# A change to a kernel

A Trainium2 kernel in raw Bass for eight cores. Each change is traced through the code before it is run; then its result is given, and at the end why.

## The inputs

From the reference program:

~~~python
kernel_name = 'mk_macaron_d1_jaxref_1024_7c04f3'
~~~

The reference program's inputs, by name, type and shape, before any split over the cores:

~~~text
L0_attn_x: float32 [16, 2048, 1024]
L0_attn_Wq: float32 [1024, 1024]
L0_attn_Wk: float32 [1024, 1024]
L0_attn_Wv: float32 [1024, 1024]
L0_attn_Wproj: float32 [1024, 1024]
L0_attn_lq1: float32 [64]
L0_attn_lk1: float32 [64]
L0_attn_lq2: float32 [64]
L0_attn_lk2: float32 [64]
L0_ffn_Wq: float32 [1024, 1024]
L0_ffn_bq: float32 [1024]
L0_ffn_Wk: float32 [1024, 1024]
L0_ffn_bk: float32 [1024]
L0_ffn_Wv: float32 [1024, 1024]
L0_ffn_bv: float32 [1024]
L0_ffn_Wr: float32 [1024, 16]
L0_ffn_br: float32 [16]
L0_ffn_Wo: float32 [256, 1024]
L0_ffn_bo: float32 [1024]
~~~

## The kernel

This version passes the check below. Parts that the changes do not touch are left out, as marked.

~~~python
import itertools
import math
import numpy as np
import ml_dtypes
import concourse.bass as bass
import concourse.mybir as mybir
from concourse.bass_utils import run_bass_kernel_spmd
F32 = mybir.dt.float32
BF16 = mybir.dt.bfloat16
U32 = mybir.dt.uint32
AF = mybir.ActivationFunctionType
ALU = mybir.AluOpType
AX = mybir.AxisListType
S = 2048
D = 1024
NT = 16
# ... lines 17 to 19 left out
NH = 8
FK = 4
FDH = 64
# ... lines 23 to 25 left out
LAMBDA_INIT = 0.8 - 0.6 * math.exp(-0.3 * 4)
# ... lines 27 to 49 left out
class Order:
    def __init__(self):
        self.count = {}
        self.at = None
    def on(self, sem):
        self.count[sem.name] = self.count.get(sem.name, 0) + 1
        self.at = (sem, self.count[sem.name])
        return sem, 1
class Mem:
    def __init__(self, nc):
# ... lines 60 to 76 left out
        sbuf = lambda n, s, d: nc.alloc_sbuf_tensor(n, list(s), d).ap()
# ... lines 78 to 88 left out
        self.wo = sbuf("wo", [128, 2048], BF16)
        self.pt = sbuf("pt", [128, 2048], BF16)
        self.zstrip = sbuf("zstrip", [128, NT * 256], BF16)
        self.zmom = sbuf("zmom", [128, 2 * NT * 6 + 64 + 32], F32)
        self.qkrstd = self.zmom[:, 256:288]
        self.stats = sbuf("stats", [128, 304], F32)
        self.rowbuf = sbuf("rowbuf", [128, 16], F32)
        self.cosb_bf = sbuf("cosb_bf", [128, NT * 32], BF16)
        self.sinb_bf = sbuf("sinb_bf", [128, NT * 32], BF16)
# ... lines 98 to 107 stand in the diff
        self.pwide = [ps[:, i * 1024:(i + 1) * 1024] for i in range(4)]
        self.psc = self.pwide[1:4]
        self.lneps_col = self.c32[:, 0:1]
        self.rmseps_col = self.c32[:, 1:2]
        self.neglam_col = self.c32[:, 2:3]
        self.lnomli_col = self.c32[:, 3:4]
        self.pcol = self.c32[:, 4:5]
        self.mr_col = self.c32[:, 5:6]
        self.ones16 = self.c32[:, 16:32]
        st = self.stats
        self.ln_mr, self.ln_lv, self.ln_r = (st[:, c0:c0 + 16] for c0 in (104, 120, 288))
        self.ln_bn = [st[:, 80:92], st[:, 92:104]]
        self.ln_mv = st[:, 32:64]
        mv = self.ln_mv.rearrange("p (t s) -> p t s", s=2)
        self.ln_mu, self.ln_var = mv[:, :, 0], mv[:, :, 1]
        vs = self.vstrips.bitcast(F32)
        self.acc = (self.scr2, vs[:, 0:1024])
        col = lambda a, n=1: self.sm[:, a:a + n]
# ... lines 126 to 143 stand in the diff
        self.qsel = self.qk_strm[:, 0:4096]
        self.ksel = self.qk_strm[:, 4096:8192]
        self.v_rows = (self.vprod, self.vprod2)
        self.ln_slots = (self.vprod2[:, 0:D], self.vprod[:, 0:D])
        self.ln_first_slots = [self.qk_strm[:, i * D:(i + 1) * D] for i in range(8)]
        scr12 = self.scr12.bitcast(BF16)
        self.p_ffn = ([scr12[:, i * 1024:(i + 1) * 1024] for i in range(4)] + [self.pt[:, 0:1024], self.pt[:, 1024:2048]],
# ... lines 151 to 156 stand in the diff
        self.z_turned = [self.qk_strm[:, 6144 + i * 1024:7168 + i * 1024] for i in range(2)]
        self.p_core = [scr12[:, i * 1024:(i + 1) * 1024] for i in range(4)] + [
            self.qk_strm[:, 4096 + i * 1024:5120 + i * 1024] for i in range(2)]
# ... lines 160 to 169 left out
        self.d_wr = a("d_wr")
# ... lines 171 to 182 left out
        self.dve = a("dve")
        self.act = a("act")
        self.pool = a("pool")
# ... lines 186 to 191 stand in the diff
            self.route[n] = a("r_" + n)
        self.wpair = a("wpair")
        self.fq, self.fq_ev, self.vinit, self.fv, self.fv_ev = a("fq"), a("fq_ev"), a("vinit"), a("fv"), a("fv_ev")
        self.fs, self.fe, self.fa, self.ff, self.fo, self.fr = a("fs"), a("fe"), a("fa"), a("ff"), a("fo"), a("fr")
        self.ap, self.ap_copy, self.ap_sq, self.ap_ms, self.ap_rs = a("ap"), a("ap_copy"), a("ap_sq"), a("ap_ms"), a("ap_rs")
        self.ap_norm, self.ap_cos, self.ap_sin, self.ap_rope = a("ap_norm"), a("ap_cos"), a("ap_sin"), a("ap_rope")
        self.wv = a("wv")
        self.av, self.av_ones, self.av_ev = a("av"), a("av_ones"), a("av_ev")
        self.cs, self.ce, self.cm, self.ca, self.cf = a("cs"), a("ce"), a("cm"), a("ca"), a("cf")
        self.c_rec, self.c_t1, self.c_bn, self.c_norm = a("c_rec"), a("c_t1"), a("c_bn"), a("c_norm")
        self.cz_var, self.cz_rs = a("cz_var"), a("cz_rs")
# ... lines 203 to 208 left out
    def ln2_turned(self, tt):
        if tt >= 9:
            return self.reg_a.rearrange("p (c t) -> p c t", c=NC)[:, :, tt * 128:(tt + 1) * 128]
        at = self.pt[:, (tt - 7) * 1024:(tt - 6) * 1024] if tt >= 7 else self.values(NT - 1 - tt)[:, 0:1024]
        return at.rearrange("p (c t) -> p c t", c=NC)
    def ln_input(self, L, i):
        tt = ln_tile(L, i)
        return self.x_early[tt - EARLY_FROM] if L == 3 and tt >= EARLY_FROM else self.x_tile(tt)
    def x_tile(self, tt):
        return self.x_res[:, tt * D:(tt + 1) * D]
GROUP = 4
FFN_BLOCKS = [(hp, qt, kt) for qt in range(NT) for hp in range(2) for kt in range(NT)]
# ... lines 221 to 233 stand in the diff
    if d == 0:
        return b + 1
# ... lines 236 to 243 stand in the diff
    return blocks[n * GROUP:(n + 1) * GROUP]
CORE_RING = [("scores", 0), ("scores", 1), ("scores", 2)]
for _n in range(0, CORE_GROUPS, 2):
    CORE_RING += [("scores", _m) for _m in (_n + 3, _n + 4) if _m < CORE_GROUPS]
    CORE_RING += [("out", quarter_before(_i)) for _m in (_n - 1, _n) for _i in tiles_from(_m)
                  if quarter_before(_i) is not None]
CORE_RING += [("out", quarter_before(_i)) for _i in tiles_from(CORE_GROUPS - 1) if quarter_before(_i) is not None]
LATE_QUARTERS = range(sum(kind == "out" for kind, _ in CORE_RING), QUARTERS)
# ... lines 252 to 265 left out
def rstd_count(L, tt):
    return sum(len(g) for g in LN_GROUPS[:L]) + sum(lo <= tt for lo, hi in LN_GROUPS[L])
# ... lines 268 to 277 left out
def ln_tile(L, i):
    if L % 3 == 2:
        return QT_ORDER[i]
    return NEXT_ORDER[i] if L == 3 else i
def pe_program(t, k):
    for b in range(NB):
        pe_router(t, k, 2 * b)
        pe_ffn(t, k, b, 0)
        pe_attn_qkv(t, k, b)
# ... lines 287 to 296 stand in the diff
            rstd = k.ln_r[:, tt:tt + 1].broadcast_to([128, 16])
            for half in range(2):
# ... lines 299 to 306 stand in the diff
        i.then_inc(k.s_mean, 1)
    t.wait_ge(k.s_mr, R + 1)
    t.matmul(small[0:16, 0:1], k.ones16, k.mr_col, start=True, stop=True).then_inc(k.s_mean, 1)
# ... lines 310 to 323 stand in the diff
        return k.ln2_turned(lo)[:, ch, :]
    if lo >= 9:
        return k.reg_a[:, ch * S + lo * 128:ch * S + hi * 128]
    return k.big_b.rearrange("p (t c) -> p t c", t=NT)[:, NT - hi:NT - lo, ch * 128:(ch + 1) * 128][:, ::-1, :]
def pe_ffn_qkv(t, k, f, L):
    second = f % 2
    for u, (w, hp, qb) in enumerate(itertools.product(range(2), range(2), range(4))):
        if qb == 0:
            t.wait_ge(k.wpair, 4 * f + 2 * w + hp + 1)
# ... lines 333 to 349 left out
        if u == 6:
# ... lines 351 to 354 left out
            i.then_inc(k.route["bias"], 1)
# ... lines 356 to 368 left out
    for tt in range(NT):
# ... lines 370 to 388 left out
def pe_ffn_out(t, k, f, i):
# ... lines 390 to 392 left out
    for half in range(2):
        cols = slice(half * 512, (half + 1) * 512)
# ... lines 395 to 398 left out
def pe_ffn_attn(t, k, f):
    n0 = FFN_GROUPS * f
    def scores(n):
# ... lines 402 to 404 left out
        for j, hi in itertools.product(range(GROUP), range(2)):
            hp, qt, kt = blocks[j]
# ... lines 407 to 414 left out
        for j, (hp, qt, kt) in enumerate(group_blocks(FFN_BLOCKS, n)):
# ... lines 416 to 446 left out
    f, L = 2 * b, 3 * b + 1
# ... lines 448 to 459 left out
        tt, w = u // 3, u % 3
# ... lines 461 to 478 left out
def core_released(t, k, b, at):
# ... lines 480 to 483 left out
    t.wait_ge(*((k.ce, CORE_GROUPS * b + n + 1) if kind == "scores" else (k.ar, QUARTERS * b + n + 1)))
def pe_attn_out(t, k, b, e):
    o, quarter = e // 4, e % 4
# ... lines 487 to 495 left out
def pe_attn_core(t, k, b):
    n0 = CORE_GROUPS * b
    def scores(n):
        pw = core_buffer(k, "scores", n)
        core_released(t, k, b, CORE_AT["scores", n])
        for j, (m, kt) in enumerate(group_blocks(CORE_BLOCKS, n)):
            d, p, side = CORE_TILES[m]
# ... lines 503 to 514 left out
    def attend(n):
        t.wait_ge(k.ce, n0 + n + 1)
        for j, (m, kt) in enumerate(group_blocks(CORE_BLOCKS, n)):
            d, p, side = CORE_TILES[m]
            last = kt == QT_PAIRS[d][side]
            if kt == 0:
# ... lines 521 to 523 left out
                if 128 * b + m >= 2:
                    t.wait_ge(k.cf, 128 * b + m - 1)
# ... lines 526 to 538 left out
    for n in range(0, CORE_GROUPS, 2):
# ... lines 540 to 542 left out
        for m in (n - 1, n):
            if m >= 0:
# ... lines 545 to 558 stand in the diff
        (k.rows[:, 192:256], w["lk2"][None, :].broadcast_to([128, 64])),
    ]:
# ... lines 561 to 563 left out
def act_program(s, k):
    c = Order()
    act_setup(s, k)
    for b in range(NB):
# ... lines 568 to 570 left out
                act_rstd(s, k, c, 0, (tt, tt + 1))
        act_router(s, k, c, 2 * b)
# ... lines 573 to 579 stand in the diff
        act_attn_core(s, k, c, b)
        act_router(s, k, c, 2 * b + 1)
# ... lines 582 to 584 left out
def act_rstd_log(s, k, c, L, group):
    lo, hi = group
    s.activation(out=k.ln_lv[:, lo:hi], in_=k.ln_var[:, lo:hi], func=AF.Ln, bias=k.lneps_col)._wait_ge(
        k.s_var, 16 * L + hi).then_inc(*c.on(k.s_log))
def act_rstd_exp(s, k, c, L, group):
    lo, hi = group
    s.activation(out=k.ln_r[:, lo:hi], in_=k.ln_lv[:, lo:hi], func=AF.Exp, scale=-0.5)._wait_ge(
        k.s_log, rstd_count(L, lo)).then_inc(*c.on(k.s_rstd))
# ... lines 593 to 595 left out
def act_router(s, k, c, R):
    r = k.route
    s.activation(out=k.r_junk, in_=k.r_row, func=AF.Exp, bias=k.r_nmx, accum_out=k.r_z)._wait_ge(
        r["nmx"], R + 1).then_inc(*c.on(k.act))
    s.activation(out=k.r_ec, in_=k.r_l, func=AF.Exp, bias=k.r_nmx).then_inc(*c.on(r["soft"]))
    s.activation(out=k.r_ge, in_=k.r_ds, func=AF.Exp)._wait_ge(r["ds"], R + 1).then_inc(*c.on(r["ge"]))
def act_ffn_weights(s, k, c, f):
    for w, hp in itertools.product(range(2), range(2)):
        c0 = (4 * w + 2 * hp) * 512
        s.copy(k.pair_weights(w, hp).rearrange("p (c s d) -> p s c d", c=NC, s=2),
               k.wsel[:, c0:c0 + 1024].rearrange("p (s c d) -> p s c d", s=2, c=NC))._wait_ge(
                   k.d_sel[2 * w + hp], 32 * (f + 1)).then_inc(*c.on(k.wpair))
def act_ffn_values(s, k, c, f):
    for tt in range(NT):
        s.copy(k.vstrips.rearrange("p (h t c) -> p h t c", h=FK, t=NT)[:, :, tt, 0:64],
               k.pb[tt % 4][:, 0:256].rearrange("p (h c) -> p h c", h=FK))._wait_ge(
                   k.fv, 16 * f + tt + 1).then_inc(*c.on(k.fv_ev))
def act_ffn_attn(s, k, c, f):
    b, ci = f // 2, f % 2
    L = 3 * b + 1 + 2 * ci
    groups = LN_GROUPS[L] if L < 3 * NB else []
    first = 8 * 1 + 4 if ci else 8 * 3 + 2
    log_at = {8 * (hi - 1) + first: (lo, hi) for lo, hi in groups if hi < NT and (ci or hi - lo == 2)}
    for n in range(FFN_GROUPS):
        s.activation(out=k.p_ffn[ci][n % 6], in_=ffn_buffer(k, "scores", n), func=AF.Exp, scale=0.125)._wait_ge(
# ... lines 621 to 628 left out
    for lo, hi in groups:
# ... lines 630 to 634 left out
def act_attn_qkv(s, k, c, b):
    sq = (k.scr, k.scr2)
    for tt in range(NT):
        for w in range(2):
# ... lines 639 to 645 left out
            s.activation(out=sq[w][:, 0:D], in_=pw, func=AF.Square).then_inc(*c.on(k.ap_sq))
# ... lines 647 to 655 left out
        s.copy(k.v_rows[tt % 2].rearrange("p (h c) -> p h c", h=NH)[:, :, 0:128],
               k.pwide[(3 * tt + 2) % 4].rearrange("p (h c) -> p h c", h=NH))._wait_ge(k.av, n + 1).then_inc(*c.on(k.av_ev))
    act_qk_rstd(s, k, c, 16 * b + NT - 1)
def act_qk_rstd(s, k, c, n):
    st = k.stats
    if n >= 1:
        s.wait_ge(k.ap_norm, 2 * n)
# ... lines 663 to 678 stand in the diff
        s.activation(out=k.p_core[n % 6], in_=core_buffer(k, "scores", n), func=AF.Exp, scale=0.125)._wait_ge(
# ... lines 680 to 691 stand in the diff
    c = Order()
    dve_setup(v, k, c)
# ... lines 694 to 705 left out
def dve_setup(v, k, c):
    for ap, val in [
        (k.ones_row_f32, 1.0), (k.ones16, 1.0), (k.lneps_col, LN_EPS), (k.rmseps_col, RMS_EPS),
        (k.lnomli_col, math.log(ONE_MINUS_LI)),
    ]:
# ... lines 711 to 722 stand in the diff
    n = 16 * L + tt
    bn = k.ln_bn[tt % 2]
    x = k.ln_input(L, tt)
# ... lines 726 to 729 left out
    v.bn_aggr(k.ln_mv[:, 2 * tt:2 * tt + 2], bn)._wait_ge(*c.at).then_inc(k.s_var, 1)
def dve_ln_apply(v, k, c, L, tt):
    n = 16 * L + tt
    one = slice(tt, tt + 1)
    if L == 0 and tt >= 8:
        v.wait_ge(*ln_landed(k, 0, tt - 8))
    if n >= 18:
        v.wait_ge(*(ln_landed(k, L, tt - 2) if tt >= 2 else ln_landed(k, L - 1, tt + 14)))
# ... lines 738 to 748 stand in the diff
    small = k.pb[5]
    wrT = k.r_wrT[R % 2]
    L = 3 * (R // 2) + 2 * (R % 2)
# ... lines 752 to 768 stand in the diff
    v.tensor_reduce(k.r_nmx, row, axis=AX.X, op=ALU.max, negate=True)._wait_ge(*c.at).then_inc(*c.on(r["nmx"]))
    v.scalar_tensor_tensor(k.r_junk2, row, k.r_l, k.r_one[:, 0:16], ALU.is_gt, ALU.mult,
                           accum_out=k.r_gt).then_inc(*c.on(k.dve))
    v.scalar_tensor_tensor(k.r_diag, row, k.r_l, k.r_lt, ALU.is_equal, ALU.mult, accum_out=k.r_eq).then_inc(*c.on(k.dve))
    v.tensor_add(k.r_rank, k.r_gt, k.r_eq)._wait_ge(*c.at).then_inc(*c.on(k.dve))
    v.tensor_scalar(k.r_hot, k.r_ranks, k.r_rank, None, ALU.is_equal)._wait_ge(*c.at).then_inc(*c.on(r["hot"]))
    v.tensor_scalar(k.r_sel, k.r_rank, float(FK), None, ALU.is_lt).then_inc(*c.on(k.dve))
    v.reciprocal(k.r_rz, k.r_z)._wait_ge(r["soft"], R + 1).then_inc(*c.on(k.dve))
# ... lines 777 to 793 stand in the diff
        if i == 0:
            v.wait_ge(k.route["bias"], f + 1)
        if f == 2 and i >= EARLY_FROM:
            v.wait_ge(k.d_x[i], 32)
        v.scalar_tensor_tensor(k.x_tile(i), k.pwide[3], 0.5, k.x_tile(i), ALU.mult, ALU.add).then_inc(*c.on(k.xb))
    v.memset(k.vstrips.rearrange("p (a c) -> p a c", c=65)[:, :, 64:65], 1.0).then_inc(*c.on(k.vinit))
    for u, (w, hp, qb) in enumerate(itertools.product(range(2), range(2), range(4))):
        v.tensor_scalar((k.qsel, k.ksel)[w][:, hp * S + qb * 512:hp * S + (qb + 1) * 512], k.pb[u % 4],
                        k.bias_col[:, 2 * w + hp:2 * w + hp + 1], k.gate_col[:, hp:hp + 1],
                        ALU.add, ALU.mult)._wait_ge(k.fq, 16 * f + u + 1).then_inc(*c.on(k.fq_ev))
        if u == 3:
            v.wait_ge(k.d_bo, 16 * (f + 1))
            v.tensor_tensor(k.bo_row[f % 2], k.pwide[3][0:1, :], k.bo_row[f % 2], ALU.add)._wait_ge(
# ... lines 807 to 813 left out
def dve_ffn_attn(v, k, c, f):
    b, ci = f // 2, f % 2
    def fixup(i):
# ... lines 817 to 820 left out
        v.tensor_mul(rd[:, 4:8], rd[:, 0:4], k.gate_row)._wait_ge(*c.at).then_inc(*c.on(k.dve))
        if z_uses(f, i) > 1:
            v.wait_ge(k.d_zf[i % 3], 16 * (z_uses(f, i) - 1))
        v.tensor_tensor(k.z_ring[i % 3].rearrange("p (a d) -> p a d", d=64), ob[:, :, 0:64],
                        rd[:, 4:8][:, :, None].broadcast_to([128, 4, 64]), ALU.mult)._wait_ge(
                            *c.at).then_inc(*c.on(k.ff))
    def add_output(i):
        x = k.x_tile(i)
        v.scalar_tensor_tensor(x, ffn_buffer(k, "out", i), 0.5, x, ALU.mult, ALU.add)._wait_ge(
            k.fo, 16 * f + i + 1).then_inc(*c.on(k.fr))
    def norm_after(i):
        L = 3 * b + 1
# ... lines 833 to 837 left out
        tt = NEXT_ORDER[j]
# ... lines 839 to 846 left out
    def centre_values(ch):
        strip = k.wv_strip.rearrange("p (h d) -> p h d", h=NH)
        v.reduce_sum(k.wv_mean, strip, axis=AX.X)._wait_ge(k.d_wv, 16 * (8 * b + ch + 1)).then_inc(*c.on(k.dve))
        v.tensor_scalar(k.wv_mean, k.wv_mean, -1.0 / 128, None, ALU.mult)._wait_ge(*c.at).then_inc(*c.on(k.dve))
        v.tensor_tensor(k.wselg[:, ch * D:(ch + 1) * D].rearrange("p (h d) -> p h d", h=NH), strip,
                        k.wv_mean[:, :, None].broadcast_to([128, NH, 128]), ALU.add)._wait_ge(*c.at).then_inc(*c.on(k.wv))
# ... lines 853 to 879 left out
def dve_attn_qkv(v, k, c, b):
    st = k.stats
# ... lines 882 to 886 left out
    for tt in range(NT):
        for w in range(2):
# ... lines 889 to 891 left out
            v.reduce_sum(st[:, 152 + 16 * w:168 + 16 * w], heads((k.scr, k.scr2)[w][:, 0:D]), axis=AX.X)._wait_ge(
# ... lines 893 to 895 left out
        if n:
            v.wait_ge(k.ap_rope, n)
        for w in range(2):
            v.tensor_tensor(heads(temps[w]), heads(qkv_f32(k, tt, w)),
                            k.qkrstd[:, 16 * w:16 * w + 16][:, :, None].broadcast_to([128, 16, 64]),
                            ALU.mult)._wait_ge(k.ap_copy, n + w + 1).then_inc(*c.on(k.ap_norm))
        if tt == 0:
# ... lines 903 to 906 left out
            for vr in k.v_rows:
                v.memset(vr.rearrange("p (h c) -> p h c", h=NH)[:, :, 128:129], 1.0).then_inc(*c.on(k.av_ones))
        cosb = k.cosb_bf[:, tt * 32:(tt + 1) * 32][:, None, None, :].broadcast_to(wide)
        sinb = k.sinb_bf[:, tt * 32:(tt + 1) * 32][:, None, None, :].broadcast_to(wide)
        for w in range(2):
            v.tensor_tensor(halves(temps[2 + w]), halves(temps[w]), cosb, ALU.mult)._wait_ge(
                k.ap_norm, n + w + 1).then_inc(*c.on(k.ap_cos))
            v.tensor_tensor(halves(temps[4 + w]), halves(temps[w])[:, :, ::-1, :], sinb, ALU.mult).then_inc(*c.on(k.ap_sin))
        for w in range(2):
# ... lines 916 to 920 left out
            v.tensor_tensor(out[:, :, 0, :], halves(temps[2 + w])[:, :, 0, :], halves(temps[4 + w])[:, :, 0, :],
                            ALU.add)._wait_ge(k.ap_sin, n + w + 1).then_inc(*c.on(k.dve))
            v.tensor_tensor(out[:, :, 1, :], halves(temps[2 + w])[:, :, 1, :], halves(temps[4 + w])[:, :, 1, :],
                            ALU.subtract).then_inc(*c.on(k.ap_rope))
def dve_attn_core(v, k, c, b):
    st, zm = k.stats, k.zmom
    L, R = 3 * b + 2, 2 * b + 1
    def z_head(i):
        d, p, side = CORE_TILES[i]
        return k.z_tiles[2 * (d % 2) + side][:, p * 128:(p + 1) * 128]
    def fixup(i):
        m = 128 * b + i
        d, p, side = CORE_TILES[i]
# ... lines 934 to 940 stand in the diff
            v.wait_ge(k.d_zT[side], 16 * (8 * b + d - 1))
        if i == 0:
            for slot in range(4):
                v.wait_ge(k.d_qk[slot], 128 * (b + 1))
        v.scalar_tensor_tensor(z_head(i), ob[:, 0:128], rd[:, 0:1], o2, ALU.mult, ALU.add)._wait_ge(
            k.c_t1, m + 1).then_inc(*c.on(k.cf))
    def statistics(i):
# ... lines 948 to 965 stand in the diff
    def add_quarter(e):
        x = k.x_tile(QT_ORDER[e // 4])[:, (e % 4) * 256:(e % 4 + 1) * 256]
        v.tensor_tensor(x, core_buffer(k, "out", e)[:, 0:256], x, ALU.add)._wait_ge(
            k.ao, QUARTERS * b + e + 1).then_inc(*c.on(k.ar))
    def norm_stats(o):
        v.wait_ge(k.ar, QUARTERS * b + 4 * o + 4)
        dve_ln_stats(v, k, c, L, o)
    def norm(o):
        if o == 0:
# ... lines 975 to 987 stand in the diff
            norm_stats(2 * (d - 2) + 1)
        if p == 4 and d >= 1:
            normalise(d - 1, 1)
        if p in (5, 6) and d >= 2:
# ... lines 992 to 1017 stand in the diff
    for tt in range(NT):
        g.dma_start(out=k.x_tile(tt), in_=xv[0, tt]).then_inc(k.d_x[tt], 16)
# ... lines 1020 to 1030 left out
def pool_exchange(g, k, b):
    yv = k.y_io.rearrange("(b t p) f -> b t p f", b=NB, p=128)
    xv = k.x_io.rearrange("(b t p) f -> b t p f", b=NB, p=128)
    for tt in range(NT):
        g.dma_start(out=yv[b, tt], in_=k.x_tile(tt))._wait_ge(
            k.fr, 16 * (2 * b + 1) + tt + 1).then_inc(k.d_y[tt], 16)
        if b + 1 < NB and tt < EARLY_FROM:
            g.wait_ge(k.d_y[tt], 16 * (b + 1))
            g.dma_start(out=k.x_tile(tt), in_=xv[b + 1, tt]).then_inc(k.d_x[tt], 16)
# ... lines 1040 to 1042 left out
    for tt in range(EARLY_FROM, NT):
        g.dma_start(out=k.x_early[tt - EARLY_FROM], in_=xv[b + 1, tt]).then_inc(k.d_early[tt - EARLY_FROM], 16)
def pool_late(g, k, b):
    xv = k.x_io.rearrange("(b t p) f -> b t p f", b=NB, p=128)
    for tt in range(EARLY_FROM, NT):
        g.wait_ge(k.d_y[tt], 16 * b)
        g.dma_start(out=k.x_tile(tt), in_=xv[b, tt]).then_inc(k.d_x[tt], 16)
# ... lines 1050 to 1052 left out
def pool_ffn(g, k, b, ci):
    f = 2 * b + ci
    w = k.wts
    slot = [k.big_b[:, i * NC * D:(i + 1) * NC * D] for i in range(2)]
# ... lines 1057 to 1062 stand in the diff
        load_wo()
    g.wait_ge(k.route["rows"], f + 1)
    for i, name in enumerate(("ffn_wq", "ffn_wk", "ffn_wv")):
        if f == 2 and i == 2:
            load_wo()
        for h in range(FK):
            g.indirect_dma_start(out=k.wsel[:, (4 * i + h) * 512:(4 * i + h + 1) * 512], out_offset=None, in_=w[name][:, :],
                                 in_offset=bass.IndirectOffsetOnAxis(ap=k.sel_rows[:, h:h + 1], axis=0)).then_inc(
# ... lines 1071 to 1073 left out
    if ci == 0:
        strips = [(c, name) for c in range(NC) for name in ("attn_wqT", "attn_wkT", "attn_wvT")]
        g.wait_ge(k.fv, 16 * (f + 1))
        for i, (ch, name) in enumerate(strips):
# ... lines 1078 to 1080 left out
            if i % 3 < 2:
                g.dma_start(out=slot[i % 3][:, ch * D:(ch + 1) * D], in_=src).then_inc(k.d_aw[i % 3], 16)
            else:
# ... lines 1084 to 1089 stand in the diff
        for j in range(2):
            g.wait_ge(k.d_v[j], 16 * (8 * b + (hi + 1 - j) // 2))
        g.dma_start(out=k.big_b.rearrange("p (t c) -> p t c", c=V_COLS)[:, lo:hi, 0:NH * 129], in_=vt[:, lo:hi, :]).then_inc(
# ... lines 1093 to 1098 left out
    for n in range(CORE_GROUPS):
# ... lines 1100 to 1103 left out
        for j, (i, kt) in enumerate(group_blocks(CORE_BLOCKS, n)):
            d, p, side = CORE_TILES[i]
            if kt == QT_PAIRS[d][side]:
# ... lines 1107 to 1112 stand in the diff
    for b in range(NB):
        sp_ffn_first(q, k, b)
        sp_attn(q, k, b)
# ... lines 1116 to 1119 left out
    for tt in range(NT):
        q.wait_ge(k.d_y[tt], 16 * NB)
def load_router_weights(q, k, second):
    q.dma_start(out=k.r_wrT[second], in_=k.wts["ffn_wrT"][:, :]).then_inc(k.d_wr, 16)
# ... lines 1124 to 1143 left out
    for tt in range(NT - 3, NT):
# ... lines 1145 to 1152 left out
        for tt in range(NT - 3, NT):
            turn_normed(q, k, 3 * b + 3, tt)
def sp_attn(q, k, b):
# ... lines 1156 to 1160 left out
    def turn_z(d, side):
        if d:
            q.wait_ge(k.ao, QUARTERS * b + 4 * (2 * d - 2 + side) + 4)
        elif b:
            q.wait_ge(k.ao, QUARTERS * b)
        q.dma_start_transpose(k.z_turned[side].rearrange("p (c t) -> p c t", c=NC),
                              k.z_tiles[2 * (d % 2) + side])._wait_ge(
                                  k.c_norm, 2 * (8 * b + d) + side + 1).then_inc(k.d_zT[side], 16)
    for tt in range(NT):
        slot = (2 * tt) % 4
        q.dma_start(out=k.qhat_d.rearrange("(t p) f -> t p f", p=128)[tt],
                    in_=k.zstrip[:, slot * 1024:(slot + 1) * 1024])._wait_ge(
                        k.ap_rope, 32 * b + 2 * tt + 1).then_inc(k.d_qk[slot], 16)
# ... lines 1174 to 1256 left out
~~~

## The check

Each version is built for the chip and then run in the instruction-level simulator with its race detector on. The run must end, and the outputs must be finite and agree with the reference within bounds. A version can fail by a data race, a semaphore race, a deadlock, NaN or inf, wrong values, a read of memory that it has not written, or a refusal by the build. The simulator fills memory that was never written with NaN and refuses most reads of bytes that still belong to an earlier tile.

## Change 1, to the kernel above

~~~diff
--- before.py
+++ after.py
@@ -98,10 +98,10 @@
         self.tri_bf = sbuf("tri_bf", [128, 128], BF16)
         self.c32 = sbuf("c32", [128, 32], F32)
         self.ones_row_f32 = sbuf("ones_row_f32", [1, 128], F32)
-        self.sm = sbuf("sm", [16, 576], F32)
+        self.sm = sbuf("sm", [16, 832], F32)
         self.sel_rows = sbuf("sel_rows", [128, 4], U32)
         self.gbv = sbuf("gbv", [128, 2], BF16)
-        self.rows = sbuf("rows", [128, 392], F32)
+        self.rows = sbuf("rows", [128, 264], F32)
         self.zst = sbuf("zst", [128, 268], F32)
         ps = nc.alloc_psum_tensor("ps", [128, 4096], F32).ap()
         self.pb = [ps[:, i * 512:(i + 1) * 512] for i in range(8)]
@@ -126,18 +126,18 @@
         self.r_lt, self.r_id, self.r_ranks, self.r_one, self.r_h128 = (
             col(0, 16), col(16, 16), col(32, 4), col(36, 128), col(164, 128))
         self.r_br = col(292)
-        self.r_bias = [col(296 + 64 * i, 64) for i in range(3)]
+        self.r_bias = [col(296, 128), col(576, 128), col(704, 128)]
         (self.r_l1, self.r_l2, self.r_l, self.r_nmx, self.r_gt, self.r_eq, self.r_rank, self.r_sel, self.r_z, self.r_rz,
          self.r_ec, self.r_ds, self.r_ge, self.r_rg, self.r_gate, self.r_nws) = (col(488 + i) for i in range(16))
         self.r_hot, self.r_hotg = col(504, 4), col(508, 4)
         self.r_junk, self.r_junk2, self.r_diag, self.r_row = (col(512 + 16 * i, 16) for i in range(4))
+        self.r_l1b, self.r_l12 = col(293), col(294)
         zf = self.zstrip.bitcast(F32)
         self.r_wrT = (self.scr[0:16, :], vs[0:16, 1024:2048])
         self.r_prod = zf[0:16, 0:1024]
-        self.r_hotb = zf[0:16, 1024:1792]
-        self.r_hotgb = zf[0:16, 1792:2048]
         self.bo_row = (self.reg_a.bitcast(F32)[0:1, 4096:5120], self.big_b.bitcast(F32)[0:1, 0:1024])
-        self.gate_col, self.gate_row, self.bias_col = self.rowbuf[:, 0:2], self.rowbuf[:, 2:6], self.rowbuf[:, 6:12]
+        self.cols8, self.gate_row = self.rowbuf[:, 0:8], self.rowbuf[:, 8:12]
+        self.gate_col, self.bias_col = self.cols8[:, 0:2], self.cols8[:, 2:8]
         self.wsel = self.wselg[:, 0:6144]
         self.z_ring = [self.zstrip[:, i * 256:(i + 1) * 256] for i in range(3)]
         self.zt_ring = [self.zstrip[:, 768 + i * 256:1024 + i * 256] for i in range(3)]
@@ -151,6 +151,7 @@
                       [self.reg_a[:, i * 1024:(i + 1) * 1024] for i in range(6)])
         self.q_turned = [self.qk_strm[:, i * 1024:(i + 1) * 1024] for i in range(4)] + [
             self.wo[:, i * 1024:(i + 1) * 1024] for i in range(2)]
+        self.mean_tmp = [self.wo.bitcast(F32)[:, i * 256:(i + 1) * 256] for i in range(2)]
         self.z_tiles = [self.zstrip[:, i * 1024:(i + 1) * 1024] for i in range(4)]
         self.wv_strip = zf[:, 1024:2048]
         self.wv_mean = self.zst[:, 260:268]
@@ -186,6 +187,7 @@
         self.lneps, self.lam_dot, self.lam_exp = a("lneps"), a("lam_dot"), a("lam_exp")
         self.xb, self.s_var, self.s_log, self.s_rstd = a("xb"), a("s_var"), a("s_log"), a("s_rstd")
         self.s_out, self.s_acc, self.s_mr, self.s_mean = a("s_out"), a("s_acc"), a("s_mr"), a("s_mean")
+        self.s_beside, self.s_half = a("s_beside"), a("s_half")
         self.route = {}
         for n in ("diag", "row", "nmx", "soft", "hot", "idx", "rows", "ds", "ge", "sum", "hotg", "hotb", "cols", "gb",
                   "gbv", "crow", "crow_ev", "bias"):
@@ -221,13 +223,19 @@
 FFN_GROUPS = len(FFN_BLOCKS) // GROUP
 QT_PAIRS = [(7, 8)] + [(15 - i, i) for i in range(7)]
 QT_ORDER = [qt for two in QT_PAIRS for qt in two]
-CORE_TILES = [(d, p, side) for d in range(NH) for p in range(NH) for side in range(2)]
+CORE_TILES = [(d, p, side) for d in range(NH - 1) for p in range(NH) for side in range(2)] + [
+    (NH - 1, p, side) for side in range(2) for p in range(NH)]
 CORE_BLOCKS = [(i, kt) for i, (d, p, side) in enumerate(CORE_TILES) for kt in range(QT_PAIRS[d][side] + 1)]
 CORE_GROUPS = len(CORE_BLOCKS) // GROUP
 PAIR_GROUPS = CORE_GROUPS // NH
 VALUE_LOADS = [(0, 0), (0, 3), (0, 7), (1, 12)]
 QUARTERS = 4 * NT
 OUT_LAG = 12
+LAST = 16 * (NH - 1)
+LAST_QUARTERS = dict(zip((0, 2, 4, 5, 6, 7, 8, 9, 10, 11, 12, 13), range(8 * (NH - 1) - OUT_LAG, QUARTERS - 8)))
+MEANS_BESIDE = 12
+LAST_PIECES = {s: [j] for j, s in enumerate((1, 3, 5, 7, 8, 11, 12, 13, 14), 8 * (NH - 3) - 5)}
+LAST_PIECES[15] = list(range(8 * (NH - 3) + 4, 4 * MEANS_BESIDE))
 def q_slot(d, side):
     return 2 * (d % 2) + side if d else 4 + side
 def q_uses(b, d):
@@ -236,8 +244,18 @@
     return 4 * b + d // 2 + 1 if d % 2 else 3 * b + d // 2
 def quarter_before(i):
     d, p, side = CORE_TILES[i]
+    if d == NH - 1:
+        return LAST_QUARTERS.get(i - LAST)
     e = NH * d + p - OUT_LAG
     return e if side == 0 and e >= 0 else None
+def moments_count(b, d, side):
+    return (NH + 1) * b + d + 1 + (d == NH - 1 and side == 1)
+def mean_pieces(i):
+    d, p, side = CORE_TILES[i]
+    if d == NH - 1:
+        return LAST_PIECES.get(i - LAST, [])
+    j = 8 * (d - 2) + p - 5
+    return [j] if side and j >= 0 else []
 def tiles_from(n):
     return [i for i, kt in group_blocks(CORE_BLOCKS, n) if kt == 0] if n >= 0 else []
 def group_blocks(blocks, n):
@@ -287,10 +305,20 @@
         pe_attn_core(t, k, b)
         pe_router(t, k, 2 * b + 1)
         pe_ffn(t, k, b, 1)
+def pe_means(t, k, R, lo, hi):
+    L = 3 * (R // 2) + 2
+    for o in range(lo, hi):
+        t.wait_ge(k.s_rstd, rstd_count(L, o))
+        rstd = k.ln_r[:, o:o + 1].broadcast_to([128, 16])
+        for half in range(2):
+            i = t.matmul(k.pb[half][0:16, 0:512], rstd, k.x_tile(QT_ORDER[o])[:, half * 512:(half + 1) * 512],
+                         start=False, stop=(o == NT - 1))
+            if o == NT - 1:
+                i.then_inc((k.s_half, k.s_mean)[half], 1)
 def pe_router(t, k, R):
     r = k.route
     small = k.pb[5]
-    one16, one128, one1 = k.r_one[:, 0:16], k.r_one, k.r_one[:, 0:1]
+    one16, one128 = k.r_one[:, 0:16], k.r_one
     if R == 0:
         for tt in range(NT):
             t.wait_ge(k.s_rstd, tt + 1)
@@ -299,8 +327,8 @@
                 i = t.matmul(k.pb[6 + half][0:16, 0:512], rstd, k.x_tile(tt)[:, half * 512:(half + 1) * 512],
                              start=(tt == 0), stop=(tt == NT - 1))
         i.then_inc(k.s_mean, 1)
-    else:
-        t.wait_ge(k.s_acc, 16 * R)
+    elif R % 2 == 0:
+        t.wait_ge(k.s_acc, 16)
         for half in range(2):
             i = t.matmul(k.pb[6 + half][0:16, 0:512], k.ones16, k.acc[R % 2][:, half * 512:(half + 1) * 512],
                          start=True, stop=True)
@@ -310,14 +338,10 @@
     t.matmul(small[0:16, 16:32], one16, k.r_diag, start=True, stop=True)._wait_ge(r["diag"], R + 1).then_inc(r["row"], 1)
     t.matmul(k.pb[4][:, 0:4], k.r_h128, k.r_hot, start=True, stop=True)._wait_ge(r["hot"], R + 1).then_inc(r["idx"], 1)
     t.matmul(small[0:16, 32:33], one16, k.r_ge, start=True, stop=True)._wait_ge(r["ge"], R + 1).then_inc(r["sum"], 1)
-    t.wait_ge(r["hotg"], R + 1)
-    for hp in range(2):
-        t.matmul(small[:, 72 + hp:73 + hp], k.r_hotgb[:, 128 * hp:128 * hp + 128], one1, start=True, stop=True)
-    t.matmul(small[:, 74:78], one128, k.r_hotg, start=True, stop=True)
-    t.wait_ge(r["hotb"], R + 1)
-    for i in range(6):
-        m = t.matmul(small[:, 78 + i:79 + i], k.r_hotb[:, 128 * i:128 * i + 128], one1, start=True, stop=True)
-    m.then_inc(r["cols"], 1)
+    cols = k.pb[6]
+    for i in range(3):
+        t.matmul(cols[:, 4 + 4 * i:8 + 4 * i], k.r_bias[i], k.r_hot, start=True, stop=True)
+    t.matmul(cols[:, 0:4], one128, k.r_hotg, start=True, stop=True)._wait_ge(r["hotg"], R + 1).then_inc(r["cols"], 1)
 LN2_RUNS = [[(0, 4)], [(4, 7), (7, 8)], [(8, 9), (9, 12)], [(12, 16)]]
 def ln2_run(k, ch, lo, hi):
     if hi - lo == 1:
@@ -545,14 +569,24 @@
                 attend(m)
     attend(CORE_GROUPS - 1)
     for e in LATE_QUARTERS:
+        if e == QUARTERS - 4:
+            t.wait_ge(k.cf, 128 * (b + 1))
+            t.wait_ge(k.s_beside, 4 * MEANS_BESIDE * (b + 1))
+            for half in range(2):
+                t.matmul(k.pb[half][0:16, 0:512], k.ones16, k.acc[1][:, half * 512:(half + 1) * 512],
+                         start=True, stop=False)
+            pe_means(t, k, 2 * b + 1, MEANS_BESIDE, NT - 2)
         pe_attn_out(t, k, b, e)
+    pe_means(t, k, 2 * b + 1, NT - 2, NT)
 SETUP_LOADS = 11
 def act_setup(s, k):
     w, cst = k.wts, k.cst
     for dst, src in [
         (k.tri_bf, cst["tri_bf"][:, :]), (k.sm[:, 0:292], cst["router"][:, :]), (k.pcol, cst["pcol"][:, :]),
-        (k.r_br, w["ffn_br"][:, :]), (k.r_bias[0], w["ffn_bq"][:, :]), (k.r_bias[1], w["ffn_bk"][:, :]),
-        (k.r_bias[2], w["ffn_bv"][:, :]),
+        (k.r_br, w["ffn_br"][:, :]),
+        (k.r_bias[0].rearrange("p (a d) -> p a d", a=2), w["ffn_bq"][:, None, :].broadcast_to([16, 2, FDH])),
+        (k.r_bias[1].rearrange("p (a d) -> p a d", a=2), w["ffn_bk"][:, None, :].broadcast_to([16, 2, FDH])),
+        (k.r_bias[2].rearrange("p (a d) -> p a d", a=2), w["ffn_bv"][:, None, :].broadcast_to([16, 2, FDH])),
         (k.rows[:, 0:64], w["lq1"][None, :].broadcast_to([128, 64])),
         (k.rows[:, 64:128], w["lk1"][None, :].broadcast_to([128, 64])),
         (k.rows[:, 128:192], w["lq2"][None, :].broadcast_to([128, 64])),
@@ -573,7 +607,7 @@
         act_ffn_weights(s, k, c, 2 * b)
         act_ffn_values(s, k, c, 2 * b)
         if b == 0:
-            s.activation(out=k.rows[:, 386:388], in_=k.rows[:, 384:386], func=AF.Exp)._wait_ge(
+            s.activation(out=k.rows[:, 258:260], in_=k.rows[:, 256:258], func=AF.Exp)._wait_ge(
                 k.lam_dot, 1).then_inc(*c.on(k.lam_exp))
         act_ffn_attn(s, k, c, 2 * b)
         act_attn_qkv(s, k, c, b)
@@ -663,16 +697,19 @@
     s.activation(out=st[:, 256:288], in_=st[:, 152:184], func=AF.Ln, bias=k.rmseps_col, scale=1.0 / HD)._wait_ge(
         k.ap_ms, 2 * n + 2).then_inc(*c.on(k.act))
     s.activation(out=k.qkrstd, in_=st[:, 256:288], func=AF.Exp, scale=-0.5)._wait_ge(*c.at).then_inc(*c.on(k.ap_rs))
+def moments_of(a, d, side):
+    return a.rearrange("p (h s) -> p h s", s=2)[:, :, side] if d == NH - 1 else a
 def act_attn_core(s, k, c, b):
     st = k.stats
     L = 3 * b + 2
-    def rstd(d):
+    def rstd(d, side):
+        cols = lambda a: moments_of(a, d, side)
         if 8 * b + d:
             s.wait_ge(k.c_norm, 2 * (8 * b + d))
-        s.activation(out=st[:, 136:152], in_=k.zmom[:, 208:224], func=AF.Ln, bias=k.lneps_col, scale=1.0 / 128)._wait_ge(
-            k.cz_var, 8 * b + d + 1).then_inc(*c.on(k.act))
-        s.activation(out=st[:, 224:240], in_=st[:, 136:152], func=AF.Exp, scale=-0.5, bias=k.lnomli_col)._wait_ge(
-            *c.at).then_inc(*c.on(k.cz_rs))
+        s.activation(out=cols(st[:, 136:152]), in_=cols(k.zmom[:, 208:224]), func=AF.Ln, bias=k.lneps_col,
+                     scale=1.0 / 128)._wait_ge(k.cz_var, moments_count(b, d, side)).then_inc(*c.on(k.act))
+        s.activation(out=cols(st[:, 224:240]), in_=cols(st[:, 136:152]), func=AF.Exp, scale=-0.5,
+                     bias=k.lnomli_col)._wait_ge(*c.at).then_inc(*c.on(k.cz_rs))
     for n in range(CORE_GROUPS):
         if n == 4:
             s.wait_ge(k.ap_norm, 32 * (b + 1))
@@ -680,12 +717,15 @@
             k.cs, CORE_GROUPS * b + n + 1).then_inc(*c.on(k.ce))
         d, at = n // PAIR_GROUPS, n % PAIR_GROUPS
         if d >= 1 and at == 7:
-            rstd(d - 1)
-        if d >= 2 and at == 19:
+            rstd(d - 1, 0)
+        log_at = 23 if d == NH - 1 else 19
+        if d >= 2 and at == log_at:
             act_rstd_log(s, k, c, L, (2 * d - 4, 2 * d - 2))
-        if d >= 2 and at == 21:
+        if d >= 2 and at == log_at + 2:
             act_rstd_exp(s, k, c, L, (2 * d - 4, 2 * d - 2))
-    rstd(NH - 1)
+        if d == NH - 1 and at == 28:
+            rstd(d, 0)
+    rstd(NH - 1, 1)
     for group in LN_GROUPS[L][6:]:
         act_rstd(s, k, c, L, group)
 def dve_program(v, k):
@@ -711,12 +751,12 @@
         v.memset(ap, val).then_inc(*c.on(k.lneps))
 def dve_lambda(v, k, c):
     R = k.rows
-    v.tensor_mul(R[:, 256:320], R[:, 0:64], R[:, 64:128]).then_inc(*c.on(k.dve))
-    v.tensor_mul(R[:, 320:384], R[:, 128:192], R[:, 192:256]).then_inc(*c.on(k.dve))
-    v.reduce_sum(R[:, 384:385], R[:, 256:320], axis=AX.X)._wait_ge(*c.at).then_inc(*c.on(k.dve))
-    v.reduce_sum(R[:, 385:386], R[:, 320:384], axis=AX.X)._wait_ge(*c.at).then_inc(*c.on(k.lam_dot))
-    v.tensor_sub(R[:, 388:389], R[:, 386:387], R[:, 387:388])._wait_ge(k.lam_exp, 1).then_inc(*c.on(k.dve))
-    v.tensor_scalar(k.neglam_col, R[:, 388:389], LAMBDA_INIT, -1.0, ALU.add, ALU.mult)._wait_ge(
+    v.tensor_mul(R[:, 0:64], R[:, 0:64], R[:, 64:128]).then_inc(*c.on(k.dve))
+    v.tensor_mul(R[:, 128:192], R[:, 128:192], R[:, 192:256]).then_inc(*c.on(k.dve))
+    v.reduce_sum(R[:, 256:257], R[:, 0:64], axis=AX.X)._wait_ge(*c.at).then_inc(*c.on(k.dve))
+    v.reduce_sum(R[:, 257:258], R[:, 128:192], axis=AX.X)._wait_ge(*c.at).then_inc(*c.on(k.lam_dot))
+    v.tensor_sub(R[:, 260:261], R[:, 258:259], R[:, 259:260])._wait_ge(k.lam_exp, 1).then_inc(*c.on(k.dve))
+    v.tensor_scalar(k.neglam_col, R[:, 260:261], LAMBDA_INIT, -1.0, ALU.add, ALU.mult)._wait_ge(
         *c.at).then_inc(*c.on(k.dve))
     v.wait_ge(*c.at)
 def dve_ln_stats(v, k, c, L, tt):
@@ -738,11 +778,11 @@
     v.tensor_scalar(ln_slot(k, L, tt), k.ln_input(L, tt), k.ln_mu[:, one], k.ln_r[:, one],
                     ALU.subtract, ALU.mult)._wait_ge(k.s_rstd, rstd_count(L, tt)).then_inc(*c.on(k.s_out))
 def dve_mean(v, k, c, R, tt):
-    x, r, acc = k.ln_input(3 * (R // 2) + 2 * (R % 2), tt), k.ln_r[:, tt:tt + 1], k.acc[R % 2]
+    x, r, acc = k.ln_input(3 * (R // 2), tt), k.ln_r[:, tt:tt + 1], k.acc[R % 2]
     if tt == 0:
         v.tensor_scalar(acc, x, r, None, ALU.mult).then_inc(k.s_acc, 1)
     else:
-        v.wait_ge(k.s_acc, 16 * (R - 1) + tt)
+        v.wait_ge(k.s_acc, tt)
         v.scalar_tensor_tensor(acc, x, r, acc, ALU.mult, ALU.add).then_inc(k.s_acc, 1)
 def dve_router(v, k, c, R):
     r = k.route
@@ -752,17 +792,27 @@
     v.wait_ge(k.s_rstd, rstd_count(L, NT - 1))
     if R == 0:
         v.wait_ge(k.d_setup, SETUP_LOADS * 16)
-        v.reduce_sum(k.r_l1, wrT, axis=AX.X)._wait_ge(k.d_wr, 16).then_inc(*c.on(k.dve))
-        v.tensor_scalar(k.r_nws, k.r_l1, -1.0 / S, None, ALU.mult)._wait_ge(*c.at).then_inc(*c.on(k.dve))
+        v.reduce_sum(k.r_l12, wrT, axis=AX.X)._wait_ge(k.d_wr, 16).then_inc(*c.on(k.dve))
+        v.tensor_scalar(k.r_nws, k.r_l12, -1.0 / S, None, ALU.mult)._wait_ge(*c.at).then_inc(*c.on(k.dve))
     v.scalar_tensor_tensor(k.ln_mr, k.ln_r, 1.0, k.ln_mu, ALU.mult, ALU.mult, accum_out=k.mr_col).then_inc(*c.on(k.s_mr))
     v.wait_ge(k.d_wr, 16 * (R + 1))
-    v.wait_ge(k.s_mean, 2 * R + 2)
     if R:
         v.wait_ge(r["gb"], R)
-    v.scalar_tensor_tensor(k.r_prod, k.pwide[3][0:16, :], 1.0 / S, wrT, ALU.mult, ALU.mult,
+    mean = k.pwide[0 if R % 2 else 3]
+    if R % 2:
+        v.wait_ge(k.s_half, R // 2 + 1)
+    else:
+        v.wait_ge(k.s_mean, 2 * R + 1)
+    v.scalar_tensor_tensor(k.r_prod[:, 0:512], mean[0:16, 0:512], 1.0 / S, wrT[:, 0:512], ALU.mult, ALU.mult,
                            accum_out=k.r_l1).then_inc(*c.on(k.dve))
+    v.wait_ge(k.s_mean, 2 * R + 1)
+    v.scalar_tensor_tensor(k.r_prod[:, 512:1024], mean[0:16, 512:1024], 1.0 / S, wrT[:, 512:1024], ALU.mult, ALU.mult,
+                           accum_out=k.r_l1b).then_inc(*c.on(k.dve))
+    prods = c.at
+    v.wait_ge(k.s_mean, 2 * R + 2)
     v.scalar_tensor_tensor(k.r_l2, k.pb[5][0:16, 0:1], k.r_nws, k.r_br, ALU.mult, ALU.add).then_inc(*c.on(k.dve))
-    v.tensor_add(k.r_l, k.r_l1, k.r_l2)._wait_ge(*c.at).then_inc(*c.on(k.dve))
+    v.tensor_add(k.r_l12, k.r_l1, k.r_l1b)._wait_ge(*prods).then_inc(*c.on(k.dve))
+    v.tensor_add(k.r_l, k.r_l12, k.r_l2)._wait_ge(*c.at).then_inc(*c.on(k.dve))
     v.tensor_scalar(k.r_diag, k.r_id, k.r_l, None, ALU.mult)._wait_ge(*c.at).then_inc(*c.on(r["diag"]))
     row = k.r_row
     v.tensor_copy(row, small[0:16, 16:32])._wait_ge(r["row"], R + 1).then_inc(*c.on(k.dve))
@@ -777,17 +827,16 @@
     v.wait_ge(*c.at)
     v.scalar_tensor_tensor(k.r_ds, k.r_ec, k.r_rz, k.r_sel, ALU.mult, ALU.mult).then_inc(*c.on(r["ds"]))
     v.tensor_scalar(k.sel_rows, k.pb[4][:, 0:4], k.pcol, None, ALU.add)._wait_ge(r["idx"], R + 1).then_inc(*c.on(r["rows"]))
-    for i in range(3):
-        v.tensor_tensor(k.r_hotb[:, 256 * i:256 * i + 256].rearrange("p (a d) -> p a d", d=64),
-                        k.r_hot[:, :, None].broadcast_to([16, 4, 64]), k.r_bias[i][:, None, :].broadcast_to([16, 4, 64]),
-                        ALU.mult).then_inc(*c.on(r["hotb"] if i == 2 else k.dve))
     v.reciprocal(k.r_rg, small[0:16, 32:33])._wait_ge(r["sum"], R + 1).then_inc(*c.on(k.dve))
     v.tensor_mul(k.r_gate, k.r_ge, k.r_rg)._wait_ge(*c.at).then_inc(*c.on(k.dve))
     v.wait_ge(*c.at)
-    v.tensor_scalar(k.r_hotg, k.r_hot, k.r_gate, None, ALU.mult).then_inc(*c.on(k.dve))
-    v.tensor_scalar(k.r_hotgb.rearrange("p (a d) -> p a d", d=64), k.r_hot[:, :, None].broadcast_to([16, 4, 64]),
-                    k.r_gate, None, ALU.mult).then_inc(*c.on(r["hotg"]))
-    v.tensor_copy(k.rowbuf[:, 0:12], small[:, 72:84])._wait_ge(r["cols"], R + 1).then_inc(*c.on(r["gb"]))
+    v.tensor_scalar(k.r_hotg, k.r_hot, k.r_gate, None, ALU.mult).then_inc(*c.on(r["hotg"]))
+    v.wait_ge(r["cols"], R + 1)
+    v.tensor_copy(k.gate_row, k.pb[6][:, 0:4]).then_inc(*c.on(k.dve))
+    for s in range(2):
+        part = slice(64 * s, 64 * s + 64)
+        picked = k.pb[6][part, 0:16].rearrange("p (a h s) -> p a h s", h=2, s=2)[:, :, :, s]
+        v.tensor_copy(k.cols8[part].rearrange("p (a h) -> p a h", h=2), picked).then_inc(*c.on(r["gb"] if s else k.dve))
     v.tensor_mul(k.gbv, k.bias_col[:, 4:6], k.gate_col)._wait_ge(*c.at).then_inc(*c.on(r["gbv"]))
 def dve_ffn_qkv(v, k, c, f):
     def add_bias(i):
@@ -934,7 +983,7 @@
         ob, rd, o2 = k.pb[i % 2], k.zst[:, 2 * (i % 2):2 * (i % 2) + 2], k.zst[:, 4 + 128 * (i % 2):132 + 128 * (i % 2)]
         v.reciprocal(rd, ob[:, 0:258].rearrange("p (a c) -> p a c", c=129)[:, :, 128:129])._wait_ge(
             k.ca, m + 1).then_inc(*c.on(k.c_rec))
-        if i and not (p == 0 and side == 0):
+        if i and i % 16:
             statistics(i - 1)
         v.tensor_scalar(o2, ob[:, 129:257], rd[:, 1:2], k.neglam_col, ALU.mult, ALU.mult)._wait_ge(k.c_rec, m + 1).then_inc(*c.on(k.c_t1))
         if p == 0 and 8 * b + d >= 2:
@@ -948,18 +997,21 @@
         d, p, side = CORE_TILES[i]
         m0 = 96 * (d % 2) + 6 * (2 * p + side)
         v.bn_stats(zm[:, m0:m0 + 6], z_head(i))._wait_ge(k.cf, 128 * b + i + 1).then_inc(*c.on(k.c_bn))
-    def moments(d):
+    def moments(d, side):
         mm = zm[:, 96 * (d % 2):96 * (d % 2) + 96].rearrange("p (t s) -> p t s", s=6)
-        var, dif, sq = (zm[:, 192 + 16 * i:208 + 16 * i] for i in range(1, 4))
-        v.wait_ge(k.c_bn, 128 * b + 16 * d + 16)
-        if 8 * b + d:
-            v.wait_ge(k.cz_rs, 8 * b + d)
+        var, dif, sq = (moments_of(zm[:, 192 + 16 * i:208 + 16 * i], d, side) for i in range(1, 4))
+        if d == NH - 1:
+            mm = mm.rearrange("p (h e) s -> p h e s", e=2)[:, :, side]
+            var, dif, sq = (a[:, :, None] for a in (var, dif, sq))
+        v.wait_ge(k.c_bn, 128 * b + 16 * d + (8 if d == NH - 1 and side == 0 else 16))
+        if moments_count(b, d, side) > 1:
+            v.wait_ge(k.cz_rs, moments_count(b, d, side) - 1)
         v.tensor_tensor(dif, mm[:, :, 1:2], mm[:, :, 4:5], ALU.subtract).then_inc(*c.on(k.dve))
         v.tensor_tensor(var, mm[:, :, 2:3], mm[:, :, 5:6], ALU.add).then_inc(*c.on(k.dve))
         v.tensor_tensor(sq, dif, dif, ALU.mult)._wait_ge(*c.at).then_inc(*c.on(k.dve))
         v.scalar_tensor_tensor(var, sq, 32.0, var, ALU.mult, ALU.add)._wait_ge(*c.at).then_inc(*c.on(k.cz_var))
     def normalise(d, side):
-        v.wait_ge(k.cz_rs, 8 * b + d + 1)
+        v.wait_ge(k.cz_rs, moments_count(b, d, side))
         z = k.z_tiles[2 * (d % 2) + side].rearrange("p (h d) -> p h d", h=NH)
         rs = st[:, 224:240].rearrange("p (h s) -> p h s", s=2)[:, :, side]
         v.tensor_tensor(z, z, rs[:, :, None].broadcast_to([128, NH, 128]), ALU.mult).then_inc(*c.on(k.c_norm))
@@ -975,13 +1027,12 @@
             for i in range(2):
                 v.wait_ge(k.d_v[i], 128 * (b + 1))
         dve_ln_apply(v, k, c, L, o)
-        dve_mean(v, k, c, R, o)
     def between(d, p):
         if quarter_before(16 * d + 2 * p) is not None:
             add_quarter(quarter_before(16 * d + 2 * p))
         if p == 0 and d >= 1:
             statistics(16 * d - 1)
-            moments(d - 1)
+            moments(d - 1, 0)
         if p == 2 and d >= 1:
             normalise(d - 1, 0)
         if p == 3 and d >= 2:
@@ -992,26 +1043,44 @@
             norm(2 * (d - 2) + p - 5)
         if p == 7 and d >= 1:
             norm_stats(2 * (d - 1))
+    def between_last(step):
+        d = NH - 1
+        if quarter_before(LAST + step) is not None:
+            add_quarter(quarter_before(LAST + step))
+        if step == 0:
+            statistics(LAST - 1)
+            moments(d - 1, 0)
+        if step in (3, 4):
+            normalise(d - 1, step - 3)
+        if step in (6, 10, 14):
+            norm_stats((11, 12, 13)[(step - 6) // 4])
+        if step in (11, 12):
+            norm(step - 1)
+        if step == 9:
+            moments(d, 0)
+        if step == 13:
+            normalise(d, 0)
     for i, (d, p, side) in enumerate(CORE_TILES):
-        if side == 0:
+        if d == NH - 1:
+            between_last(i - LAST)
+        elif side == 0:
             between(d, p)
         fixup(i)
     statistics(len(CORE_TILES) - 1)
-    moments(NH - 1)
-    o = QUARTERS // 4 - 3
-    for e in range(4 * o, 4 * o + 4):
+    moments(NH - 1, 1)
+    for e in range(QUARTERS - 8, QUARTERS - 6):
         add_quarter(e)
-    norm_stats(o)
-    normalise(NH - 1, 0)
     normalise(NH - 1, 1)
-    for i in (o - 1, o):
-        norm(i)
-    for i in (o + 1, o + 2):
-        for e in range(4 * i, 4 * i + 4):
-            add_quarter(e)
-        norm_stats(i)
-    for i in (o + 1, o + 2):
-        norm(i)
+    for e in range(QUARTERS - 6, QUARTERS - 4):
+        add_quarter(e)
+    norm_stats(14)
+    norm(12)
+    norm(13)
+    for e in range(QUARTERS - 4, QUARTERS):
+        add_quarter(e)
+    norm_stats(15)
+    norm(14)
+    norm(15)
 def pool_program(g, k):
     c = Order()
     xv = k.x_io.rearrange("(b t p) f -> b t p f", b=NB, p=128)
@@ -1057,6 +1126,8 @@
     def load_wo():
         if f:
             g.wait_ge(k.fo, 16 * f)
+        if ci:
+            g.wait_ge(k.s_beside, 4 * MEANS_BESIDE * (b + 1))
         g.dma_start(out=k.wo.rearrange("p (c f) -> p c f", f=D),
                     in_=w["ffn_wo"].rearrange("(c p) f -> p c f", p=128)).then_inc(k.d_wo, 16)
     if f != 2:
@@ -1084,6 +1155,21 @@
                 if ch:
                     g.wait_ge(k.wv, 8 * b + ch)
                 g.dma_start(out=k.wv_strip, in_=src).then_inc(k.d_wv, 16)
+def pool_mean(g, k, c, b, j):
+    o, quarter = j // 4, j % 4
+    n = 4 * MEANS_BESIDE * b + j
+    cols = slice(quarter * 256, (quarter + 1) * 256)
+    x, r, acc = k.x_tile(QT_ORDER[o])[:, cols], k.ln_r[:, o:o + 1], k.acc[1][:, cols]
+    g.wait_ge(k.s_rstd, rstd_count(3 * b + 2, o))
+    if o == 0:
+        if quarter == 0:
+            g.wait_ge(k.ap_rope, 32 * (b + 1))
+        g.tensor_scalar(acc, x, r, None, ALU.mult).then_inc(k.s_beside, 1)
+    else:
+        tmp = k.mean_tmp[j % 2]
+        g.wait_ge(k.s_beside, n - 1)
+        g.tensor_scalar(tmp, x, r, None, ALU.mult).then_inc(*c.on(k.pool))
+        g.tensor_tensor(acc, acc, tmp, ALU.add)._wait_ge(*c.at).then_inc(k.s_beside, 1)
 def pool_attn(g, k, c, b):
     vt = k.vhat_d.rearrange("(t p) c -> p t c", p=128)
     def load_values(i, lo, hi):
@@ -1107,6 +1193,8 @@
                 pt = k.p_core[n % 6].rearrange("p (a q) -> p a q", a=2)[:, :, j * 128:(j + 1) * 128]
                 g.tensor_tensor(pt, pt, k.tri_bf[:, None, :].broadcast_to([128, 2, 128]), ALU.mult)._wait_ge(
                     k.ce, CORE_GROUPS * b + n + 1).then_inc(*c.on(k.cm))
+                for piece in mean_pieces(i):
+                    pool_mean(g, k, c, b, piece)
 def sp_program(q, k):
     for tt in range(NT):
         turn_normed(q, k, 0, tt)
~~~

### Trace

**Step 1. Hunks in order.**
- `sm` grows from 576 to 832 columns, `rows` shrinks to 264.
- `r_bias` becomes three 128-wide strips. `r_l1b`, `r_l12` and `cols8` are new; `r_hotb` and `r_hotgb` go.
- `mean_tmp` lies over `wo`. New semaphores are `s_beside` and `s_half`.
- `CORE_TILES` for d=7 runs side 0, then side 1. `LAST_QUARTERS`, `LAST_PIECES`, `moments_count` and `mean_pieces` are new.
- `pe_means` accumulates in pb[0], pb[1]. Router columns move to pb[6].
- The late quarters include the mean. Setup loads the biases doubled. Lambda works in place.
- ACT's `rstd` takes a side. `dve_mean` serves only even R. The router product is split in halves.
- `moments` takes a side; `between_last` and the tail are new.
- Pool gains `pool_mean`; `load_wo` gains a wait.

**Step 2. Columns and space.** `r_br` is 292, `r_l1b` 293, `r_l12` 294. `r_bias` covers 296–423, 576–703 and 704–831, and the junk strips end at 576, so nothing overlaps. `rows` is used up to 260. Net growth is 1024−512 = 512 bytes per partition; the total cannot be formed.

**Step 3. Setup and lambda.** There are still 7+4 = 11 loads. Each bias load has shape [16,2,64] on both sides; a repeated source is legal by the Trainium skill's DMA page. The in-place products feed 256 and 257, ACT writes 258:260, and the subtraction reads those.

**Step 4. Router columns.** `r_bias[i]` [16,128] against `r_hot` [16,4] gives [128,4] at 4+4i. The gates go to 0:4. `picked` reads 4a+2h+s: a=0 is the gate of head 2h+s, a=1..3 the biases. `cols8` is (a h), so `bias_col[2w+hp]` is right on both partition halves.

All four matmuls start in one bank. `first_mm` clears bits, not data (PSUM page), and the columns are disjoint, so earlier results survive.

Does PE write pb[6] while DVE reads the mean there? The bias matmuls follow the `hot` wait on PE, and `hot` comes after both product reads. Later, `crow` is summed from pwide[3] and needs `gbv`, which follows the copies; its wait is in left-out lines.

**Step 5. Mean counts.** For odd R, o=15 gives `s_half` +1 and `s_mean` +1, then the small matmul gives +1. R=1: `s_half` 1, `s_mean` 3 then 4. The waits are R//2+1 = 1, 2R+1 = 3 and 2R+2 = 4. R=0 and R=2 give one plus one. `s_acc` is now raised only by even R's `dve_mean`, matching waits of 16 and tt. The first half reads pb[0] while PE may write pb[1], another bank.

**Step 6. pb[0] and pb[1].** They held attend's outputs `ob`. `t.wait_ge(k.cf, 128 * (b + 1))` covers every fixup read. The last four late quarters run between the accumulating matmuls; `psc` is pwide[1:4]. `core_buffer` itself is left out, but that ring avoids pwide[0]. The next FFN writes pb[0] after `wpair`, which follows the gathers, `rows` and thus the mean reads.

**Step 7. Pieces.** d=2 gives j=0..2, d=3 3..10, d=4 11..18, d=5 19..26, d=6 27..34, steps 1,3,5,7,8,11..14 give 35..43, and step 15 gives 44..47. That is 48 = 4·12, the count awaited by PE and `load_wo`.

Each wait n−1 means pieces through j−2 are complete: tmp[j%2] was last read by j−2 and the acc quarter last written by j−4. The tmp read waits on `k.pool`. All operands are SBUF fp32, legal on Pool.

**Step 8. Is `mean_tmp` still a query buffer?** It covers wo columns 0..1023, which is `q_turned[4]`. `q_slot` gives 4 only for d=0, side 0. The first tmp use is j=4 in d=3, after Pool waited for `ce` of a d=3 group, so d=0 scores have ended. `load_wo` afterwards waits for `s_beside`. acc[1] is vstrips; its first write waits `ap_rope` 32(b+1).

**Step 9. Can Pool stall the ring?** PAIR_GROUPS is 34. Piece 0 follows the mask at d=2, p=5, side 1, block 101, group 25; ACT's exp is at 21. Piece 40 follows step 11: d=7 has 10 blocks on side 0 and 7 on side 1, so step 11 ends at block 107, group 26; exp is at 25. Its log at 23 needs `norm_stats(11)` at step 6, group 15. The stall cannot close a cycle.

**Step 10. Quarters.** Earlier tiles give 0..43, the map 44..55, so the late ones are 56..63. Step 6 needs 48 counted: quarter 47 was step 5. Step 10 needs 52: quarter 51 was step 9. Step 14 needs 56: quarter 55 was step 13. Quarter 48 needs z(6,0), normalised at step 3; quarter 52 needs z(6,1), step 4.

**Step 11. Moments.** At step 9, statistics through step 7 have run, since fixup(8) does statistics of the previous tile: count 112+8, exactly the wait. `moments_count(0,7,0)` is 8 and side 1 is 9; ACT runs `rstd` nine times a block, and the next block's first wait is 9. `rstd(7,0)` is at group 28; `normalise(7,0)` at step 13 (block 115) waits there after quarter 55 is added, and ACT then depends only on step 9. Side columns are disjoint, so `rstd(7,1)` does not overwrite what `normalise(7,0)` reads. z_tiles reuse waits at p==0 of each side, now steps 0 and 8.

**Step 12. Tail.** Quarters 56..59 use z(7,0). PE before quarter 60 waits for o=12,13, whose stats are at steps 10 and 14; ACT's last log groups follow `rstd(7,1)`, fed before quarter 56. The passing tail also applied norm 12 before stats 14, so their group cannot include 14. SP sees the old order: normalise(6), norms 10 and 11, normalise(7), norms 12..15. The `q_turned` wait for d=7 side 1, now first read at step 8, is left out.

**Step 13. Split products.** `r_l12` waits for `prods`, the second product; the first is earlier on the strict-FIFO Vector queue. `r_l` waits for `r_l12`, after `r_l2`. The copies feeding `gbv` end with the `gb` increment on the same queue.

**Step 14. Weighing.** Counts, lifetimes and order agree in all printed places. The riskiest new access is the accumulation in pb[0] and pb[1] beside the late quarters, closed by the `cf` wait and `psc = pwide[1:4]`; next is `mean_tmp` in `wo`, closed by slot 4 serving d=0 only. The residue is the unseen query wait and ring code. The forecast is a pass.

Verdict before the run: it passes the check (chance of passing: 77 in 100).

### Result

The version passed the check. It also gave the right result on a Trainium2 chip.

## Why change 1 passed

A near version failed with a data race:

~~~text
PsumBankConflict: PSUM bank conflict (core 0): DVE READ(ps) and the earlier PE WRITE(ps) both use PSUM bank 5, partitions 0-31, and nothing orders them: the earlier instruction is PE instruction #39 and engine DVE is only synchronized with PE instructions through #36.
Prior Instruction I-101 :  PE Matmult out=[dt.float32@ps_set+2648:[[4096, 128], [1, 4]]] in=[dt.float32@sm_set+504:[[832, 16], [1, 4]], dt.float32@sm_set+704:[[832, 16], [1, 128]]] start_tensor_calc=True stop_tensor_calc=True tile_size=(32, 128) tile_position=(0, 0) 
[cut]
~~~

From that version to this one:

~~~diff
--- before.py
+++ after.py
@@ -339,7 +339,8 @@
     t.matmul(k.pb[4][:, 0:4], k.r_h128, k.r_hot, start=True, stop=True)._wait_ge(r["hot"], R + 1).then_inc(r["idx"], 1)
     t.matmul(small[0:16, 32:33], one16, k.r_ge, start=True, stop=True)._wait_ge(r["ge"], R + 1).then_inc(r["sum"], 1)
+    cols = k.pb[6]
     for i in range(3):
-        t.matmul(small[:, 80 + 4 * i:84 + 4 * i], k.r_bias[i], k.r_hot, start=True, stop=True)
-    t.matmul(small[:, 76:80], one128, k.r_hotg, start=True, stop=True)._wait_ge(r["hotg"], R + 1).then_inc(r["cols"], 1)
+        t.matmul(cols[:, 4 + 4 * i:8 + 4 * i], k.r_bias[i], k.r_hot, start=True, stop=True)
+    t.matmul(cols[:, 0:4], one128, k.r_hotg, start=True, stop=True)._wait_ge(r["hotg"], R + 1).then_inc(r["cols"], 1)
 LN2_RUNS = [[(0, 4)], [(4, 7), (7, 8)], [(8, 9), (9, 12)], [(12, 16)]]
 def ln2_run(k, ch, lo, hi):
@@ -832,8 +833,8 @@
     v.tensor_scalar(k.r_hotg, k.r_hot, k.r_gate, None, ALU.mult).then_inc(*c.on(r["hotg"]))
     v.wait_ge(r["cols"], R + 1)
-    v.tensor_copy(k.gate_row, small[:, 76:80]).then_inc(*c.on(k.dve))
+    v.tensor_copy(k.gate_row, k.pb[6][:, 0:4]).then_inc(*c.on(k.dve))
     for s in range(2):
         part = slice(64 * s, 64 * s + 64)
-        picked = small[part, 76:92].rearrange("p (a h s) -> p a h s", h=2, s=2)[:, :, :, s]
+        picked = k.pb[6][part, 0:16].rearrange("p (a h s) -> p a h s", h=2, s=2)[:, :, :, s]
         v.tensor_copy(k.cols8[part].rearrange("p (a h) -> p a h", h=2), picked).then_inc(*c.on(r["gb"] if s else k.dve))
     v.tensor_mul(k.gbv, k.bias_col[:, 4:6], k.gate_col)._wait_ge(*c.at).then_inc(*c.on(r["gbv"]))
~~~

The change replaces the six bias matmuls that waited for `r["hotb"]` with three that carry no wait of their own. They stand on PE's queue behind the matmul that waits for `r["ge"]`, so they may run while DVE is still in the router. The place that could break is their PSUM bank. `cols = k.pb[6]` keeps it right: DVE's last earlier read of bank 6 in an even router, the first mean product (the second reads bank 7), precedes `r["hot"]` on DVE's queue. Its next reads follow `v.wait_ge(r["cols"], R + 1)`, whose increment sits on the last of the four matmuls.

The near version wrote the same results to `small`, bank 5. Its message names PE #39, output offset 2648 = 5·512 + 88, which is the bias matmul for i = 2 at 80 + 4·2. DVE was synchronised through #36, three matmuls earlier: the one carrying `r["sum"]`. The DVE read is not named before the cut; likely it is `v.reciprocal(k.r_rg, small[0:16, 32:33])`, which waits only for `r["sum"]`. Columns 32 and 88 are disjoint, yet bank and partitions 0-31 are shared.

The message applies that bank rule, and the PSUM page has it too: two engines on one bank and quadrant collide whatever the address. The near version on a chip: not run.

The trace in hindsight. Step 4 decided it: bias matmuls follow `hot`, and `hot` follows both product reads, of which only the first, in an even router, is in bank 6. It did not say what the move away from bank 5 avoids, the `r["sum"]` read beside the bias writes, and step 14 ranked other accesses as riskier. The counts hold: 48 pieces, 34 groups per pair, quarters 44 to 55, nine moments per block. Step 12 inferred the LN group from the passing tail, since `LN_GROUPS` is not printed. Steps 4, 6, 12 and 14 also left open the `crow` wait, `core_buffer` and the side-1 query wait; the pass settles these for the checker, and the chip run gave the right result.

To carry over. When matmuls are hoisted to an earlier wait, list every access, read or write, by another engine to the same PSUM bank and partition quadrant that neither that wait nor a wait on the matmuls' own completion signal orders, even at other columns.
